# A change to a kernel

A Trainium2 kernel in Tile. Each change is traced through the code before it is run; then its result is given, and at the end why.

## The inputs

The reference program's inputs, by name, type and shape:

~~~text
x: float32 [4, 512, 256]
ctx_1024: float32 [4, 1601, 256]
L0_xattn_gamma_media: float32 [256]
L0_xattn_beta_media: float32 [256]
L0_xattn_gamma_lat: float32 [256]
L0_xattn_beta_lat: float32 [256]
L0_xattn_Wq: float32 [256, 1024]
L0_xattn_bq: float32 [1024]
L0_xattn_Wkv: float32 [256, 2048]
L0_xattn_bkv: float32 [2048]
L0_xattn_Wo: float32 [1024, 256]
L0_xattn_bo: float32 [256]
L0_ffn_w_router: float32 [256, 8]
L0_ffn_w1: float32 [8, 256, 1024]
L0_ffn_w2: float32 [8, 1024, 256]
L0_ffn_bias: float32 [1, 1, 256]
L1_xattn_Wq: float32 [256, 256]
L1_xattn_Wk: float32 [256, 256]
L1_xattn_Wv: float32 [256, 256]
L1_ffn_W1: float32 [8, 256, 1024]
L1_ffn_b1: float32 [8, 1024]
L1_ffn_W2: float32 [8, 1024, 256]
L1_ffn_b2: float32 [8, 256]
L1_ffn_Wr: float32 [256, 8]
L1_ffn_br: float32 [8]
~~~

## The kernel

This version passes the check below. Parts that the changes do not touch are left out, as marked.

~~~python
from contextlib import ExitStack, contextmanager
import concourse.bass as bass
import concourse.tile as tile
from concourse import mybir
from concourse._compat import with_exitstack
from concourse.masks import make_identity
F32 = mybir.dt.float32
I32 = mybir.dt.int32
AF = mybir.ActivationFunctionType
ALU = mybir.AluOpType
AX = mybir.AxisListType
PSUM = bass.MemoryType.PSUM
DRAM = bass.MemoryType.DRAM
P = 128
B, S, D = 4, 512, 256
M = 1601
NT = S // P
NX = B * NT
DC = D // P
# ... lines 20 to 24 left out
NM = -(-M // P)
TAIL = M - (NM - 1) * P
NB = -(-L // P)
# ... lines 28 to 30 left out
HG = P // DH1
E, FF = 8, 1024
FC = FF // P
CAP = 2 * B * S // E
SLOTS = E * CAP
HALF = CAP // 2
CT = HALF // P
NOWHERE = 65536.0
T = B * S
G = 256
GR = G // P
# ... lines 42 to 48 stand in the diff
WIDE = WB2 + FC
KV = DC * M + NM * D
assert KV >= 2 * WIDE - WB1
def rows_of(i, n, tail):
    return tail if i == n - 1 else P
@with_exitstack
def xattn_ffn_twice(ctx: ExitStack, tc: tile.TileContext, a: dict, out: bass.AP):
    nc = tc.nc
    @contextmanager
    def in_order(*engines):
        block = nc.cur_bb.bb
        start = len(block.instructions)
        yield
        assert nc.cur_bb.bb is block
        last = {}
        for k, ins in enumerate(block.instructions):
# ... lines 65 to 77 left out
    const = ctx.enter_context(tc.tile_pool(name="const", bufs=1))
    dram = ctx.enter_context(tc.tile_pool(name="dram", bufs=1, space=DRAM))
    ident = const.tile([P, P], F32, name="ident")
    make_identity(nc, ident)
# ... lines 82 to 88 left out
    def ln_moments(pool, src, n, tail=P, mv=None, some=None):
# ... lines 90 to 93 left out
        for i in some or range(n):
            r = rows_of(i, n, tail)
            st = pool.tile([P, 6], F32, tag="bnst", name="st")
            nc.vector.bn_stats(st[:r], src[:r, i, :])
            nc.vector.bn_aggr(mv[:r, i, :], st[:r])
# ... lines 99 to 107 left out
    def ln_scale(pool, mv, n, root=None):
# ... lines 109 to 111 left out
        nc.vector.tensor_tensor(t, rs, rs, ALU.mult)
        nc.vector.tensor_tensor(t, t, ve, ALU.mult)
        nc.vector.tensor_scalar(t, t, -0.5, 1.5, ALU.mult, ALU.add)
# ... lines 115 to 124 left out
    def transposed(psum, tag, dst, src, n):
        for c in range(DC):
            tp = psum.tile([P, 4, P], F32, tag=tag, name="tp")
# ... lines 128 to 136 left out
    rows_a = dram.tile([E * G, PAY], F32, name="rows_a")
# ... lines 138 to 157 left out
    before = const.tile([P, P], F32, name="before")
# ... lines 159 to 171 left out
    slot = [const.tile([P, NX], I32, name=f"slot{k}") for k in range(2)]
    wr = const.tile([P, DC, E], F32, name="wr")
    bias = const.tile([P, D], F32, name="bias")
    def route(b, rt, wide_rt, psum, tag):
# ... lines 176 to 187 left out
        def choose():
# ... lines 189 to 202 left out
            nc.vector.tensor_reduce(m, sc, AX.X, ALU.max)
            nc.vector.tensor_tensor(sc, sc, spread(m), ALU.subtract)
            nc.scalar.activation(sc, sc, AF.Exp)
            nc.vector.tensor_reduce(m, sc, AX.X, ALU.add)
            nc.vector.reciprocal(m, m)
            nc.vector.tensor_tensor(sc, sc, spread(m), ALU.mult)
            hot, chosen = [], []
            for k in range(2):
                pk, ck, hk, cand = prob[k][:, mine_b], small(f"c{k}"), wide(f"hot{k}"), wide("cand")
                nc.vector.tensor_reduce(pk, sc, AX.X, ALU.max)
                nc.vector.tensor_tensor(cand, sc, spread(pk), ALU.is_equal)
                nc.vector.scalar_tensor_tensor(cand, cand, -64.0, iota, ALU.mult, ALU.add)
                nc.vector.tensor_reduce(ck, cand, AX.X, ALU.min)
                nc.vector.tensor_tensor(hk, cand, spread(ck), ALU.is_equal)
                nc.vector.tensor_scalar(ck, ck, 64.0, None, ALU.add)
                if k == 0:
                    nc.vector.scalar_tensor_tensor(sc, hk, -4.0, sc, ALU.mult, ALU.add)
                hot.append(hk)
                chosen.append(ck)
# ... lines 222 to 236 left out
            for k in range(2):
                off, at, mine = small("off"), small("at"), wide("mine")
                nc.vector.tensor_tensor(mine, hot[k], ps, ALU.mult)
                nc.vector.tensor_reduce(off, mine, AX.X, ALU.add)
                nc.vector.scalar_tensor_tensor(at, chosen[k], float(CAP), off, ALU.mult, ALU.add)
                nc.vector.tensor_scalar(off, off, float(CAP), NOWHERE, ALU.is_ge, ALU.mult)
                nc.vector.tensor_tensor(at, at, off, ALU.add)
                nc.vector.tensor_copy(slot[k][:, mine_b], at)
        def send():
            for t in range(NT):
                for k in range(2):
                    j = b * NT + t
                    nc.gpsimd.indirect_dma_start(
                        out=slot_x[:, :],
                        out_offset=bass.IndirectOffsetOnAxis(ap=slot[k][:, j : j + 1], axis=0),
                        in_=xn[:, t, :],
                        in_offset=None,
                        bounds_check=SLOTS - 1,
                        oob_is_err=False,
                    )
        return [normalize, choose, send]
    def collect(b):
        got = []
        def one_of(t, k):
            j = b * NT + t
            g = gat.tile([P, D], F32, tag="g", name="g")
            nc.vector.memset(g, 0.0)
            nc.gpsimd.indirect_dma_start(
                out=g,
                out_offset=None,
                in_=slot_y[:, :],
                in_offset=bass.IndirectOffsetOnAxis(ap=slot[k][:, j : j + 1], axis=0),
                bounds_check=SLOTS - 1,
                oob_is_err=False,
            )
            got.append(g)
        return got, [lambda t=t, k=k: one_of(t, k) for t in range(NT) for k in range(2)]
    def add_collected(b, got, tiles=range(NT)):
        for t in tiles:
            for k in range(2):
                j = b * NT + t
                xs = x[b][:, t, :]
                nc.vector.scalar_tensor_tensor(
                    xs, got[2 * t + k], prob[k][:, j : j + 1], xs, ALU.mult, ALU.add
                )
    lane_i = brief.tile([P, 1], I32, name="lane_i")
    nc.gpsimd.iota(lane_i, pattern=[[0, 1]], base=0, channel_multiplier=1)
    lane = const.tile([P, 1], F32, name="lane")
    nc.vector.tensor_copy(lane, lane_i)
    number_i = brief.tile([P, NG], I32, name="number_i")
    nc.gpsimd.iota(number_i, pattern=[[1, NG]], base=0, channel_multiplier=0)
    number = const.tile([P, NG], F32, name="number")
    nc.vector.tensor_copy(number, number_i)
    brief_of.close()
    full = const.tile([P, T // G], F32, name="full")
    nc.vector.tensor_scalar(full, number[:, : T // G], float(G), None, ALU.mult)
    notafter = const.tile([P, E, E], F32, name="notafter")
    for e in range(E):
        nc.vector.memset(notafter[:, e, :], 0.0)
        nc.vector.memset(notafter[:, e, : e + 1], 1.0)
# ... lines 297 to 299 left out
    place_a = [const.tile([P, NX], I32, name=f"place_a{k}") for k in range(2)]
    place_b = [const.tile([P, NX], I32, name=f"place_b{k}") for k in range(2)]
# ... lines 302 to 310 left out
    def clear_rows(empty):
        for rows in (rows_a, rows_b):
            n = rows.shape[0]
            for i in range(0, n, 4 * P):
                some = rows[i : min(i + 4 * P, n), :]
                tc.keep_in_program_order(
                    nc.sync.dma_start(
                        some.rearrange("(p r) d -> p r d", p=P),
                        empty.unsqueeze(1).to_broadcast([P, some.shape[0] // P, PAY]),
                    )
                )
                yield
    def route2(b, two, psum, tag, first=0, n=NT):
        xb = x[b][:, first : first + n, :]
        pay = two.tile([P, n, PAY], F32, tag="pay", name="pay")
        mv = ln_moments(two, xb, n)
        root = ln_root(two, mv, n)
        yield
# ... lines 329 to 345 left out
        ps = psum.tile([P, n, E], F32, tag=tag, name="ps_l2")
# ... lines 347 to 361 left out
        lg, wb, keep, rest = wide("lg"), wide("wb"), wide("keep"), wide("rest")
# ... lines 363 to 395 left out
        ps = psum.tile([P, n, E], F32, tag=tag, name="ps_c2")
# ... lines 397 to 405 left out
        for k in range(2):
            off, place, at, out_of = small("off2"), wide("place"), small("at2"), small("out_of")
# ... lines 408 to 427 left out
        tp = psum.tile([P, 4, P], F32, tag=tag, name="tp_w")
# ... lines 429 to 445 left out
        for rows, at in ((rows_a, place_a), (rows_b, place_b))[b == B - 1 :]:
            for k in range(2):
                for t in range(n):
                    j = b * NT + first + t
                    nc.gpsimd.indirect_dma_start(
# ... lines 451 to 453 left out
                        in_offset=None,
# ... lines 455 to 458 left out
    with ExitStack() as st:
        w = st.enter_context(tc.tile_pool(name="a_w", bufs=1, side="right"))
        gone = st.enter_context(tc.tile_pool(name="a_gone", bufs=1, side="right"))
        rt = st.enter_context(tc.tile_pool(name="a_rt", bufs=1, side="right"))
        one = st.enter_context(tc.tile_pool(name="a_one", bufs=1))
        two = st.enter_context(tc.tile_pool(name="a_two", bufs=2))
        ps_s = st.enter_context(tc.tile_pool(name="a_ps_s", bufs=1, space=PSUM))
        ps_t = st.enter_context(tc.tile_pool(name="a_ps_t", bufs=2, space=PSUM))
        ps_o = st.enter_context(tc.tile_pool(name="a_ps_o", bufs=1, space=PSUM))
# ... lines 468 to 479 left out
        def load_ctx(b):
            t = gone.tile([P, NM, D], F32, tag="ctx", name="ctx_b")
            full = (NM - 1) * P
# ... lines 483 to 518 left out
        def keys_input(b, ctx_b):
            state = {}
# ... lines 521 to 524 left out
            def latents():
                state["lat"] = lat = gone.tile([P, NT, D], F32, tag="lat", name="lat")
# ... lines 527 to 534 left out
            def group(src, n0, n, col, gb, tail, total):
                for c in range(DC):
                    tp = ps_t.tile([P, 4, P], F32, tag="t", name="tp")
                    width = 0
# ... lines 539 to 545 left out
                    at = col
                    while at < col + width:
# ... lines 548 to 550 left out
                        of = flat[:, at - col : at - col + m]
                        if m <= 32:
                            to = kvin[:, c, c0, k, :m]
                        else:
                            to = kvin[:, c, c0 : c0 + m // 32, k, :]
                            of = of.rearrange("p (c i) -> p c i", i=32)
                        if c:
                            nc.scalar.activation(
# ... lines 559 to 562 left out
                                bias=gb[:, 1, c : c + 1],
# ... lines 564 to 571 left out
            def first(n0):
# ... lines 573 to 576 left out
                for i in range(n):
                    r = rows_of(n0 + i, NM, TAIL)
                    st = two.tile([P, 6], F32, tag="bnst", name="st")
# ... lines 580 to 584 left out
                for i in range(n):
                    r = rows_of(n0 + i, NM, TAIL)
                    of = ctx_b[:r, n0 + i, :]
# ... lines 588 to 590 left out
            if b == 0:
                steps = [latents, latents_again, lambda: group(state["lat"], 0, NT, 0, gbl, P, NT)]
# ... lines 593 to 607 left out
        def queries_keys(h):
# ... lines 609 to 624 left out
            def keys(k):
# ... lines 626 to 635 left out
                to = kT.rearrange("p (k j) -> p k j", k=4)
# ... lines 637 to 749 left out
        tiles = {}
# ... lines 751 to 755 left out
        for n in range(n_steps + 4):
# ... lines 757 to 787 left out
            if 1 <= n <= n_steps:
                p = (n - 1) // 2
                if n % 2:
                    tiles[p] = two.tile([P, NB, 2 * P], F32, tag="pT", name="pT")
# ... lines 792 to 797 left out
                    tiles[n // 2, "of"] = (inv, h, b, t // 2)
# ... lines 799 to 803 left out
            if 0 <= p < n_steps // 2:
                if part == 0:
                    tiles["ps"] = ps_o.tile([P, 2 * P], F32, tag="o", name="ps_o")
# ... lines 807 to 810 left out
                            tiles["ps"],
                            tiles[p],
                            v_of[part],
                            tiles[p, "of"][1],
# ... lines 815 to 822 left out
            if pieces and part == 1:
                tiles["oT"] = oT = two.tile([P, 2 * P], F32, tag="oT", name="oT")
                nc.scalar.copy(oT, tiles["ps"])
# ... lines 826 to 828 left out
    gat = ctx.enter_context(tc.tile_pool(name="gat", bufs=2 * NT))
    kvst = ctx.enter_context(ExitStack())
    kv1 = kvst.enter_context(tc.tile_pool(name="kv1", bufs=2))
    w1p = kvst.enter_context(tc.tile_pool(name="w1p", bufs=1))
# ... lines 833 to 838 left out
    cw = w1p.tile([P, DC * (M + 3 * D)], F32, name="cw")
# ... lines 840 to 843 left out
    def keys_values(psum, tag, b, evacuate=evacuate):
# ... lines 845 to 875 left out
        steps = [lambda j0=j0: some_keys(0, j0) for j0 in range(0, M, 512)]
# ... lines 877 to 927 left out
    rest = M // 512 * 512
# ... lines 929 to 933 left out
    def maxima(u, g):
# ... lines 935 to 938 left out
        at = 0
        for t, j0, n in pieces[g]:
            q0 = f * QH + t * P
            for i in range(HG):
                rows = slice(i * DH1, (i + 1) * DH1)
# ... lines 944 to 952 left out
        for pair in range(2):
            of = pss[pair][:, :, :at].rearrange("p i (t n) -> p t i n", n=n)
# ... lines 955 to 971 left out
        ps = banks["m"].tile([P, 2, QH], F32, tag="m", name="ps_r")
# ... lines 973 to 981 left out
    with ExitStack() as st:
        two = st.enter_context(tc.tile_pool(name="b_two", bufs=2, side="right"))
        rt = st.enter_context(tc.tile_pool(name="b_rt", bufs=1, side="right"))
        ps_h = st.enter_context(tc.tile_pool(name="b_ps_h", bufs=2, space=PSUM))
        ps_y = st.enter_context(tc.tile_pool(name="b_ps_y", bufs=1, space=PSUM))
        ps_t = st.enter_context(tc.tile_pool(name="b_ps_t", bufs=1, space=PSUM))
        ps_s = st.enter_context(tc.tile_pool(name="b_ps_s", bufs=2, space=PSUM))
        banks.update(s=ps_s, m=ps_t)
# ... lines 990 to 992 left out
        def fetched(e, half):
# ... lines 994 to 1000 left out
        def turned(e, half, sx, w1, w2):
            sxT = two.tile([P, DC, HALF], F32, tag="xT", name="sxT")
            tp = ps_t.tile([P, DC, CT, P], F32, tag="m", name="tp_x")
            for c in range(DC):
                for t in range(CT):
                    nc.tensor.transpose(tp[:, c, t, :], sx[:, t, c * P : (c + 1) * P], ident)
            nc.vector.tensor_copy(sxT, tp.rearrange("p c t q -> p c (t q)"))
            return e, half, sxT, w1, w2
        def hidden(e, half, sxT, w1, w2):
            hT = two.tile([P, FC, HALF], F32, tag="hT", name="hT")
            for f0 in range(0, FC, 2):
                ps = ps_h.tile([P, 2, HALF], F32, tag="h", name="ps_h")
                for f in range(2):
                    for c in range(DC):
                        nc.tensor.matmul(
                            ps[:, f, :],
                            lhsT=w1[:, c, (f0 + f) * P : (f0 + f + 1) * P],
                            rhs=sxT[:, c, :],
                            start=c == 0,
                            stop=c == DC - 1,
                        )
                nc.scalar.activation(hT[:, f0 : f0 + 2, :], ps, AF.Gelu_apprx_tanh)
            return e, half, hT, w2
# ... lines 1024 to 1037 left out
        def all_experts(half, beside):
            here = turned(*fetched(0, half))
            last = None
            for e in range(E):
# ... lines 1042 to 1045 left out
                if e + 1 < E:
                    here = turned(*fetched(e + 1, half))
# ... lines 1048 to 1052 left out
            assert next(beside, None) is None
        empty = rt.tile([P, PAY], F32, name="empty")
        nc.gpsimd.memset(empty, 0.0)
        nc.gpsimd.memset(empty[:, D : D + 1], NOWHERE)
        def clears():
            for e in range(E):
# ... lines 1059 to 1063 left out
                yield
            yield from clear_rows(empty)
        clear = clears()
        kvs = []
        def keys_first():
            normalize()
            yield
            choose()
            send()
            yield
            *kv, steps = keys_values(ps_s, "s", 0)
            kvs.append(kv)
            for k, f in enumerate(steps):
                f()
                if k % 2:
                    yield
        normalize, choose, send = route(B - 1, rt, soon, ps_t, "m")
        all_experts(0, keys_first())
        ps = ps_t.tile([P, 2, E], F32, tag="m", name="ps_r")
# ... lines 1083 to 1085 left out
        nc.vector.tensor_scalar(odd[:, 0, :], ps[:, 0, :], float(HALF), None, ALU.is_gt)
        nc.vector.tensor_scalar(odd[:, 1, :], ps[:, 1, :], float(HALF), None, ALU.is_lt)
        odds = rt.tile([P, 1], F32, name="odds")
        nc.vector.tensor_reduce(odds, odd.rearrange("p k e -> p (k e)"), AX.X, ALU.add)
        odds_i = rt.tile([P, 1], I32, name="odds_i")
        nc.vector.tensor_copy(odds_i, odds)
        again = nc.values_load(odds_i[0:1, 0:1], min_val=0, max_val=2 * E)
        with tc.If(again > 0):
            for half in range(2):
                for e in range(E):
                    results(*hidden(*turned(*fetched(e, half))))
        got0, steps = collect(0)
        for f in steps:
            f()
        def keys_next():
            *kv, steps = keys_values(ps_s, "s", 1)
            kvs.append(kv)
            for f in steps[:6]:
                f()
            yield
            add_collected(0, got0)
            for k, f in enumerate(steps[6:]):
                f()
                if k % 3 == 2:
                    yield
            begin(0)
            for _ in queries(0, qTs[0]):
                yield
            load_queries(0)
            for g in range(len(pieces)):
                maxima(0, g)
                yield
            negated(0)
# ... lines 1119 to 1124 stand in the diff
        six = st.enter_context(tc.tile_pool(name="c_six", bufs=6))
        ps_s = st.enter_context(tc.tile_pool(name="c_ps_s", bufs=3, space=PSUM))
        ps_o = st.enter_context(tc.tile_pool(name="c_ps_o", bufs=1, space=PSUM))
        ps_m = st.enter_context(tc.tile_pool(name="c_ps_m", bufs=1, space=PSUM))
        banks.update(s=ps_s, m=ps_m)
        keyed = [one.tile([P, 2, M], F32, name=f"keyed{o}") for o in range(DC)]
        of_ones = ones[:, 0:1].to_broadcast([P, M])
        for t in keyed:
            nc.scalar.activation(t[:, 0], of_ones, AF.Copy, scale=in_row[:, 0:1])
            nc.vector.tensor_scalar(t[:, 1], of_ones, in_row[:, 0:1], None, ALU.mult)
# ... lines 1135 to 1143 left out
        sums = {}
        def weights(u, j):
            b, o, f = units[u]
            r = rows_of(j, NM, TAIL)
            ps = ps_s.tile([P, 2, 512], F32, tag="s", name="ps_w")
# ... lines 1149 to 1158 left out
            if j in (0, by_pool[0]):
                pT = two.tile([P, 2, 512], F32, tag=f"sum{k}", name=f"sum{k}")
                sums[u, k] = pT
# ... lines 1162 to 1165 left out
        def add_weights(u, j, pT):
# ... lines 1167 to 1169 left out
            r = rows_of(j, NM, TAIL)
            to = sums[u, k][:r]
            (nc.gpsimd if k else nc.vector).tensor_tensor(to, to, pT[:r], ALU.add)
        def weigh(u, j, pT, ps):
            b, o, f = units[u]
            r = rows_of(j, NM, TAIL)
            for i in range(HG):
                h = o * HG + i
                pair, s = divmod(i, 2)
                nc.tensor.matmul(
# ... lines 1180 to 1183 left out
                    stop=j == NM - 1,
                )
        def closing(u, ps):
# ... lines 1187 to 1189 left out
            yield
            ps = ps_m.tile([P, QH], F32, tag="m", name="ps_n")
            for k in range(2):
                for i in range(HG):
                    pair, s = divmod(i, 2)
                    nc.tensor.matmul(
                        ps[i * DH1 : (i + 1) * DH1, :],
                        lhsT=ones[:, :DH1],
                        rhs=sums[u, k][:, s, pair * QH : (pair + 1) * QH],
# ... lines 1199 to 1201 left out
            by = one.tile([P, QH], F32, tag="by", name="by")
            nc.scalar.copy(by, ps)
            yield
            ps = ps_m.tile([P, 2 * P + 2 * HG], F32, tag="m", name="tp_o")
            tp, tot = ps[:, : 2 * P], ps[:, 2 * P :]
            for t in range(2):
                nc.tensor.transpose(tp[:, t * P : (t + 1) * P], oT[:, t * P : (t + 1) * P], ident)
                nc.tensor.matmul(
                    tot[:, t * HG : (t + 1) * HG],
                    lhsT=by[:, t * P : (t + 1) * P],
                    rhs=ident[:, ::DH1],
# ... lines 1213 to 1217 left out
            got = one.tile([P, 2 * HG, DH1], F32, tag="got", name="got")
            nc.vector.tensor_tensor(
                got,
                tp.rearrange("p (h d) -> p h d", d=DH1),
                inv.unsqueeze(2).to_broadcast([P, 2 * HG, DH1]),
                ALU.mult,
            )
            xs = x[b][:, 2 * f : 2 * f + 2, o * P : (o + 1) * P]
            nc.vector.tensor_tensor(
                xs, xs, got.rearrange("p (t h) d -> p t (h d)", t=2), ALU.add
            )
        n_units, per_batch = len(units), 4 * NM
        at = {}
        first_weights = []
        def load_first_weights():
            gs = []
            for i in range(0, WB1, D):
                g = gat.tile([P, D], F32, tag="g", name="w_g")
                nc.sync.dma_start(g, a["wall"][:P, i : i + D])
                gs.append(g)
            t = kv1.tile([P, KV], F32, tag="kv", name="w_kv")
# ... lines 1239 to 1250 stand in the diff
            for k in range(count):
                put(step + k * every, lambda: next(gen, None))
        for u in range(1, n_units):
            put(NM * u - 5, lambda u=u: negated(u))
            put(NM * u - 4, lambda u=u: to_row(u))
            put(NM * u - 12, lambda u=u: load_queries(u))
        for b in range(B):
            s0 = per_batch * b
            if b:
                put(s0 - 10, lambda b=b: load_keys(b, 0))
                put(s0, lambda b=b: load_keys(b, 1))
                spread(s0 + 10, route2(b - 1, one, ps_s, "s"), 2, 24)
            if b + 1 < B:
                put(s0 + 1, lambda b=b: begin(b + 1))
                got, steps = collect(b + 1)
                for k, f in enumerate(steps):
                    put(s0 + 1 + k, f)
                for t in range(NT):
                    put(
                        s0 + 14 + 2 * t,
                        lambda b=b, got=got, t=t: add_collected(b + 1, got, (t,)),
                    )
                def later(b=b):
                    yield from queries(b + 1, qTs[b + 1])
                spread(s0 + 22, later(), 2, 5)
            if 1 <= b and b + 1 < B:
                def projected(b=b):
                    *kv, steps = keys_values(ps_s, "s", b + 1, nc.scalar.copy)
                    kvs.append(kv)
                    yield
                    for f in steps:
                        f()
# ... lines 1283 to 1288 stand in the diff
        for g in range(3):
            maxima(1, g)
        ahead = {}
        for u in range(1, n_units):
            for g in range(len(pieces)):
                step = NM * u - 6 - NM + 2 * g
                if step >= 0 or g >= 3:
                    ahead.setdefault(max(step, 0) // 2, []).append((u, g))
        held = []
        for step in range(0, NM * n_units + 10, 2):
            fresh = []
            for k in range(step, step + 2):
                u, j = divmod(k, NM)
                if u < n_units:
                    fresh.append((u, j, weights(u, j)))
                if k == step:
                    for g in ahead.pop(step // 2, ()):
                        maxima(*g)
            for h in held:
                add_weights(*h)
            for uw, jw, pT in held:
# ... lines 1310 to 1312 left out
                if jw == NM - 1:
                    ending = closing(uw, ps_of)
                    next(ending)
                    put(step + 4, lambda ending=ending: next(ending))
                    put(step + 6, lambda ending=ending: next(ending, None))
            for k in range(step, step + 2):
                for f in at.pop(k, []):
                    f()
            held = fresh
        assert not at and not ahead, (sorted(at), sorted(ahead))
    soonst.close()
    with ExitStack() as st:
        one = st.enter_context(tc.tile_pool(name="d_one", bufs=1))
# ... lines 1326 to 1354 stand in the diff
            if e < len(first_weights):
                w = first_weights[e]
            else:
                t = room(e)
                tc.keep_in_program_order(
                    nc.sync.dma_start(t, a["wall"][e * P : (e + 1) * P, :])
                )
                w = columns(t)
            def share_of(to, weights):
# ... lines 1364 to 1397 stand in the diff
            for f in range(FC):
                nc.tensor.matmul(
                    ps,
                    lhsT=hT[:, f, r * P : (r + 1) * P],
                    rhs=w(WB1 + f * D, D),
                    start=f == 0,
                    stop=f == FC - 1,
                )
            return ps
        flat_out = out.rearrange("b s d -> (b s) d")
        def add_out(y, to, n=T):
            nc.gpsimd.indirect_dma_start(
                out=flat_out[:n, :],
                out_offset=bass.IndirectOffsetOnAxis(ap=to, axis=0),
                in_=y,
                in_offset=None,
                bounds_check=n - 1,
                oob_is_err=False,
# ... lines 1416 to 1424 stand in the diff
            return t.unsqueeze(at).to_broadcast(shape)
        def table():
            ps = ps_t.tile([P, 2, E], F32, tag="t", name="ps_n")
            for k, t in enumerate((taken2, taken_a)):
                nc.tensor.matmul(ps[:, k, :], lhsT=ones, rhs=t, start=True, stop=True)
            ps_x = ps_t.tile([P, NX], F32, tag="t", name="ps_x")
# ... lines 1431 to 1500 stand in the diff
                )
                rows.append(got)
            t = room(k)
            nc.gpsimd.indirect_dma_start(
# ... lines 1505 to 1517 stand in the diff
            yield from route2(B - 1, two, ps_t, "t")
            yield from table()
# ... lines 1520 to 1562 stand in the diff
                    nc.vector.memset(acc, 0.0)
                    for r in range(GR):
                        j = b * NT + t0 + r
                        got = spare.tile([P, PAY], F32, tag=f"rows{r}", name=f"again{r}")
                        nc.vector.memset(got, 0.0)
                        for of, at in ((rows_a, place_a), (rows_b, place_b)):
                            nc.gpsimd.indirect_dma_start(
                                out=got,
                                out_offset=None,
                                in_=of[:, :],
                                in_offset=bass.IndirectOffsetOnAxis(
                                    ap=at[0][:, j : j + 1], axis=0
                                ),
                                bounds_check=of.shape[0] - 1,
                                oob_is_err=False,
                            )
                        rows.append(got)
                    xT = turned(rows, spare)
                    for e in range(E):
                        t = room(2 + e % 2)
                        nc.sync.dma_start(t, a["wall"][e * P : (e + 1) * P, :])
                        w = columns(t)
                        hT = hidden(w, xT, spare)
                        for r in range(GR):
                            ps = second(w, hT, r)
                            nc.vector.scalar_tensor_tensor(
                                acc[:, r, :],
                                ps,
                                extra[:, b * NT + t0 + r, e : e + 1],
                                acc[:, r, :],
                                ALU.mult,
                                ALU.add,
                            )
                    for r in range(GR):
# ... lines 1597 to 1602 stand in the diff
        return np.ascontiguousarray(np.asarray(v).reshape(-1, P).T)
    g = {k: np.asarray(v) for k, v in inputs.items()}
    bkv = g["L0_xattn_bkv"]
    a = {
        "x": g["x"],
        "ctx": g["ctx_1024"],
        "ctxT": g["ctx_1024"].transpose(0, 2, 1),
        "gamma_media": by_partition(g["L0_xattn_gamma_media"]),
        "beta_media": by_partition(g["L0_xattn_beta_media"]),
        "gamma_lat": by_partition(g["L0_xattn_gamma_lat"]),
# ... lines 1613 to 1623 left out
        "bias": g["L0_ffn_bias"].reshape(D),
        "wqT": g["L1_xattn_Wq"].T,
        "wkT": g["L1_xattn_Wk"].T,
        "wvT": g["L1_xattn_Wv"].T,
        "wall": np.concatenate(
            [
                g["L1_ffn_W1"].reshape(E, DC, P, FF).transpose(0, 2, 1, 3).reshape(E * P, WB1),
                g["L1_ffn_W2"].reshape(E, FC, P, D).transpose(0, 2, 1, 3).reshape(E * P, FC * D),
                g["L1_ffn_b1"].reshape(E, FC, P).transpose(0, 2, 1).reshape(E * P, FC),
            ],
            axis=1,
# ... lines 1635 to 1640 left out
def kernel(**inputs):
# ... lines 1642 to 1645 left out
    for name, v in _laid_out(inputs).items():
        full = f"in_{name}_dram"
        arrays[full] = v
        aps[name] = nc.dram_tensor(
            full, v.shape, mybir.dt.from_np(v.dtype), kind="ExternalInput"
# ... lines 1651 to 1656 left out
~~~

## The check

Each version is built for the chip and then run in the instruction-level simulator with its race detector on. The run must end, and the outputs must be finite and agree with the reference within bounds. A version can fail by a data race, a semaphore race, a deadlock, NaN or inf, wrong values, a read of memory that it has not written, or a refusal by the build. The simulator fills memory that was never written with NaN and refuses most reads of bytes that still belong to an earlier tile. Tile gives a tile its slot at its first write; tiles of one tag take their slots in the order in which the code first writes them, while other ready work may be reordered; a deadlock over slots is found when the kernel is built.

## Change 1, to the kernel above

~~~diff
--- before.py
+++ after.py
@@ -42,7 +42,9 @@
 PLACES = T + G
 ROWS = E * PLACES
 NG = (2 * T - 2 * G + E * (G - 1)) // G
-SURE = 13
+SURE = [True, True, False] * 3 + [True, True, True, False]
+SURE_LONG = sum(SURE)
+SURE_SHORT = len(SURE) - SURE_LONG
 PAY = D + 1 + E
 WB1 = DC * FF
 WB2 = WB1 + FC * D
@@ -1119,6 +1121,27 @@
             to_row(0)
         all_experts(1, keys_next())
         assert next(clear, None) is None
+    def turned_rows(rows, xT, tp):
+        for c in range(DC):
+            for r, some in enumerate(rows):
+                nc.tensor.transpose(tp[:, c, r, :], some[:, c * P : (c + 1) * P], ident)
+        nc.vector.tensor_copy(xT, tp.rearrange("p c r q -> p c (r q)"))
+    def hidden_some(w, xT, hT, f0, ps):
+        n = xT.shape[-1]
+        for f in range(2):
+            for c in range(DC):
+                at = c * FF + (f0 + f) * P
+                nc.tensor.matmul(
+                    ps[:, f, :n],
+                    lhsT=w(at, P),
+                    rhs=xT[:, c, :],
+                    start=c == 0,
+                    stop=c == DC - 1,
+                )
+        for f in range(2):
+            nc.scalar.activation(
+                hT[:, f0 + f, :], ps[:, f, :n], AF.Gelu, bias=w(WB2 + f0 + f, 1)
+            )
     with ExitStack() as st:
         one = st.enter_context(tc.tile_pool(name="c_one", bufs=1))
         two = st.enter_context(tc.tile_pool(name="c_two", bufs=2))
@@ -1239,12 +1262,26 @@
             rest = t[:, WIDE:]
             nc.sync.dma_start(rest[:, : WIDE - WB1], a["wall"][:P, WB1:])
             nc.sync.dma_start(t[:, :WIDE], a["wall"][P : 2 * P, :])
-            nc.sync.dma_start(cw[:, :WIDE], a["wall"][2 * P : 3 * P, :])
             def first(i, n):
                 return gs[i // D][:, i % D : i % D + n] if i < WB1 else rest[:, i - WB1 : i - WB1 + n]
             first_weights.append(first)
             first_weights.append(lambda i, n: t[:, i : i + n])
-            first_weights.append(lambda i, n: cw[:, i : i + n])
+        first_rows = []
+        first_h = cw[:, : FC * G].rearrange("p (f q) -> p f q", f=FC)
+        first_x = cw[:, FC * G : (FC + DC) * G].rearrange("p (c q) -> p c q", c=DC)
+        def load_first_rows():
+            for r in range(2 * GR):
+                at = (FC + DC) * G + r * PAY
+                got = cw[:, at : at + PAY]
+                nc.sync.dma_start(got, rows_a[r * P : (r + 1) * P, :])
+                first_rows.append(got)
+        def turn_first():
+            ps = ps_s.tile([P, DC, GR, 2 * P], F32, tag="s", name="tp_f")
+            turned_rows(first_rows[:GR], first_x, ps.rearrange("p c r q -> p (c r q)")[:, : 2 * G].rearrange("p (c r q) -> p c r q", c=DC, r=GR))
+        def first_layer(fs):
+            for f0 in fs:
+                ps = ps_s.tile([P, 2, 512], F32, tag="s", name="ps_f")
+                hidden_some(first_weights[0], first_x, first_h, f0, ps)
         def put(step, *fs):
             at.setdefault(step, []).extend(fs)
         def spread(step, gen, every=1, count=8):
@@ -1283,6 +1320,10 @@
                         yield
                 spread(s0 + 2, projected(), 2, 16)
         put(per_batch * (B - 1) + 4, load_first_weights)
+        put(NM * n_units - 6, load_first_rows)
+        put(NM * n_units - 2, turn_first)
+        put(NM * n_units + 2, lambda: first_layer(range(0, FC // 2, 2)))
+        put(NM * n_units + 5, lambda: first_layer(range(FC // 2, FC, 2)))
         load_keys(0, 0)
         load_keys(0, 1)
         ordered = st.enter_context(in_order(*computing))
@@ -1326,29 +1367,29 @@
         two = st.enter_context(tc.tile_pool(name="d_two", bufs=2))
         three = st.enter_context(tc.tile_pool(name="d_three", bufs=3))
         new = st.enter_context(tc.tile_pool(name="d_new", bufs=1))
-        five = st.enter_context(tc.tile_pool(name="d_five", bufs=5))
+        eight = st.enter_context(tc.tile_pool(name="d_eight", bufs=8))
         ps_h = st.enter_context(tc.tile_pool(name="d_ps_h", bufs=3, space=PSUM))
         ps_y = st.enter_context(tc.tile_pool(name="d_ps_y", bufs=2, space=PSUM))
         ps_t = st.enter_context(tc.tile_pool(name="d_ps_t", bufs=2, space=PSUM))
         spare = st.enter_context(tc.tile_pool(name="d_spare", bufs=1))
         def told(rows, share_of):
-            to = five.tile([P, GR], I32, tag="to", name="to")
-            share = five.tile([P, GR], F32, tag="share", name="share")
-            for r in range(GR):
-                nc.vector.tensor_copy(to[:, r : r + 1], rows[r][:, D : D + 1])
-                share_of(share[:, r : r + 1], rows[r][:, D + 1 :])
-            return rows, to, share
+            to = eight.tile([P, GR], I32, tag="to", name="to")
+            share = eight.tile([P, GR], F32, tag="share", name="share")
+            for r, some in enumerate(rows):
+                nc.vector.tensor_copy(to[:, r : r + 1], some[:, D : D + 1])
+                share_of(share[:, r : r + 1], some[:, D + 1 :])
+            return to, share
         def room(k):
+            if k % 4 == 0:
+                return cw[:, :WIDE]
             if k % 4 == 2:
-                return cw[:, :WIDE]
-            if k % 4 == 3:
                 return new.tile([P, WIDE], F32, tag="w", name="w_e")
             return kv1.tile([P, KV], F32, tag="kv", name="w_e")[:, :WIDE]
         def columns(t):
             return lambda i, n: t[:, i : i + n]
         def first_tile(e):
-            rows = []
-            for r in range(GR):
+            rows = first_rows[e * GR : (e + 1) * GR]
+            for r in range(len(rows), GR):
                 got = three.tile([P, PAY], F32, tag=f"rows{r}", name=f"rows{r}")
                 nc.sync.dma_start(got, rows_a[e * G + r * P : e * G + (r + 1) * P, :])
                 rows.append(got)
@@ -1364,34 +1405,16 @@
                 nc.vector.tensor_copy(to, weights[:, e : e + 1])
             return w, rows, share_of
         def turned(rows, two=two):
-            xT = two.tile([P, DC, G], F32, tag="xT2", name="xT2")
-            tp = ps_t.tile([P, DC, GR, P], F32, tag="t", name="tp2")
-            for c in range(DC):
-                for r in range(GR):
-                    nc.tensor.transpose(tp[:, c, r, :], rows[r][:, c * P : (c + 1) * P], ident)
-            nc.vector.tensor_copy(xT, tp.rearrange("p c r q -> p c (r q)"))
+            n = len(rows)
+            xT = two.tile([P, DC, G], F32, tag="xT2", name="xT2")[:, :, : n * P]
+            tp = ps_t.tile([P, DC, n, P], F32, tag="t", name="tp2")
+            turned_rows(rows, xT, tp)
             return xT
         def hidden(w, xT, two=two):
-            hT = two.tile([P, FC, G], F32, tag="hT2", name="hT2")
+            n = xT.shape[-1]
+            hT = two.tile([P, FC, G], F32, tag="hT2", name="hT2")[:, :, :n]
             for f0 in range(0, FC, 2):
-                ps = ps_h.tile([P, 2, G], F32, tag="h", name="ps_h2")
-                for f in range(2):
-                    for c in range(DC):
-                        at = c * FF + (f0 + f) * P
-                        nc.tensor.matmul(
-                            ps[:, f, :],
-                            lhsT=w(at, P),
-                            rhs=xT[:, c, :],
-                            start=c == 0,
-                            stop=c == DC - 1,
-                        )
-                for f in range(2):
-                    nc.scalar.activation(
-                        hT[:, f0 + f, :],
-                        ps[:, f, :],
-                        AF.Gelu,
-                        bias=w(WB2 + f0 + f, 1),
-                    )
+                hidden_some(w, xT, hT, f0, ps_h.tile([P, 2, G], F32, tag="h", name="ps_h2"))
             return hT
         def second(w, hT, r):
             ps = ps_y.tile([P, D], F32, tag="y", name="ps_y2")
@@ -1416,9 +1439,9 @@
                 compute_op=ALU.add,
             )
         def results(w, to, share, hT, n=T):
-            for r in range(GR):
+            for r in range(hT.shape[-1] // P):
                 ps = second(w, hT, r)
-                y = five.tile([P, D], F32, tag=f"y{r}", name=f"y{r}")
+                y = eight.tile([P, D], F32, tag=f"y{r}", name=f"y{r}")
                 nc.vector.tensor_scalar(y, ps, share[:, r : r + 1], None, ALU.mult)
                 add_out(y, to[:, r : r + 1], n)
         def bc(t, shape, at):
@@ -1431,70 +1454,97 @@
             nc.tensor.matmul(ps_x, lhsT=ones, rhs=over, start=True, stop=True)
             count = one.tile([P, 2, E], F32, name="count")
             nc.vector.tensor_copy(count, ps)
-            counts = one.tile([P, 2], F32, name="counts")
-            nc.vector.tensor_reduce(counts[:, 1:], ps_x, AX.X, ALU.add)
+            counts = one.tile([P, 4], F32, name="counts")
+            nc.vector.tensor_reduce(counts[:, 3:], ps_x, AX.X, ALU.add)
             yield
             skip = one.tile([P, E], F32, name="skip")
             nc.vector.tensor_scalar(skip, count[:, 1, :], float(G), None, ALU.min)
             rest = one.tile([P, E], F32, name="rest")
             nc.vector.tensor_tensor(rest, count[:, 0, :], skip, ALU.subtract)
             steps = one.tile([P, E, T // G], F32, name="steps")
+            beyond_p = one.tile([P, E], F32, name="beyond_p")
+            nc.vector.tensor_scalar(beyond_p, rest, -float(P), None, ALU.add)
             nc.vector.tensor_tensor(
-                steps, bc(rest, [P, E, T // G], 2), bc(full, [P, E, T // G], 1), ALU.is_gt
+                steps, bc(beyond_p, [P, E, T // G], 2), bc(full, [P, E, T // G], 1), ALU.is_gt
             )
             tiles = one.tile([P, E], F32, name="tiles")
             nc.vector.tensor_reduce(tiles, steps, AX.X, ALU.add)
-            upto = one.tile([P, E], F32, name="upto")
-            sums = one.tile([P, E, E], F32, name="sums")
-            nc.vector.tensor_tensor(sums, bc(tiles, [P, E, E], 1), notafter, ALU.mult)
-            nc.vector.tensor_reduce(upto, sums, AX.X, ALU.add)
-            nc.vector.tensor_copy(counts[:, :1], upto[:, E - 1 :])
+            behind = one.tile([P, E], F32, name="behind")
+            nc.vector.scalar_tensor_tensor(behind, tiles, float(G), skip, ALU.mult, ALU.add)
+            short = one.tile([P, E], F32, name="short")
+            nc.vector.tensor_tensor(short, count[:, 0, :], behind, ALU.is_gt)
             yield
-            past = one.tile([P, NG, E], F32, name="past")
-            nc.vector.tensor_tensor(
-                past, bc(number, [P, NG, E], 2), bc(upto, [P, NG, E], 1), ALU.is_ge
-            )
-            which = one.tile([P, NG], F32, name="which")
-            nc.vector.tensor_reduce(which, past, AX.X, ALU.add)
-            w_at = one.tile([P, NG], F32, name="w_at")
-            w_idx = one.tile([P, NG], I32, name="w_idx")
-            nc.vector.tensor_scalar(w_at, which, float(E - 1), float(P), ALU.min, ALU.mult)
-            nc.vector.tensor_scalar(w_at, w_at, lane[:, 0:1], None, ALU.add)
-            nc.vector.tensor_copy(w_idx, w_at)
-            mine = one.tile([P, NG, E], F32, name="mine2")
-            nc.vector.tensor_scalar(mine, past, -1.0, 1.0, ALU.mult, ALU.add)
-            nc.vector.tensor_tensor(mine[:, :, 1:], mine[:, :, 1:], past[:, :, : E - 1], ALU.mult)
-            yield
-            spent = one.tile([P, NG, E], F32, name="spent")
-            x_at = one.tile([P, NG], F32, name="x_at")
-            nc.vector.tensor_tensor(spent, past, bc(tiles, [P, NG, E], 1), ALU.mult)
-            nc.vector.tensor_reduce(x_at, spent, AX.X, ALU.add)
-            nc.vector.tensor_tensor(x_at, number, x_at, ALU.subtract)
-            held = one.tile([P, NG], F32, name="held")
-            nc.vector.tensor_scalar(held, which, float(E), float(G), ALU.is_lt, ALU.mult)
-            nc.vector.tensor_tensor(x_at, x_at, held, ALU.mult)
-            nc.vector.tensor_tensor(spent, mine, bc(skip, [P, NG, E], 1), ALU.mult)
-            nc.vector.tensor_reduce(held, spent, AX.X, ALU.add)
-            nc.vector.tensor_tensor(x_at, x_at, held, ALU.add)
-            nc.vector.scalar_tensor_tensor(x_at, which, float(PLACES), x_at, ALU.mult, ALU.add)
-            nc.vector.tensor_scalar(x_at, x_at, lane[:, 0:1], None, ALU.add)
-            x_idx = one.tile([P, GR, NG], I32, name="x_idx")
-            nc.vector.tensor_copy(x_idx[:, 0, :], x_at)
-            for r in range(1, GR):
-                nc.vector.tensor_scalar(x_at, x_at, float(P), None, ALU.add)
-                nc.vector.tensor_copy(x_idx[:, r, :], x_at)
-            state.update(mine=mine, w_idx=w_idx, x_idx=x_idx, counts=counts)
+            for k, (of, n, width, places) in enumerate(
+                ((tiles, NG, GR, skip), (short, E, 1, behind))
+            ):
+                def two_dim(name, n=n, k=k):
+                    return one.tile([P, n], F32, name=f"{name}{k}")
+                upto = two_dim("upto", E)
+                sums = one.tile([P, E, E], F32, name=f"sums{k}")
+                nc.vector.tensor_tensor(sums, bc(of, [P, E, E], 1), notafter, ALU.mult)
+                nc.vector.tensor_reduce(upto, sums, AX.X, ALU.add)
+                nc.vector.tensor_copy(counts[:, k + 1 : k + 2], upto[:, E - 1 :])
+                past = one.tile([P, n, E], F32, name=f"past{k}")
+                nc.vector.tensor_tensor(
+                    past, bc(number[:, :n], [P, n, E], 2), bc(upto, [P, n, E], 1), ALU.is_ge
+                )
+                which = two_dim("which")
+                nc.vector.tensor_reduce(which, past, AX.X, ALU.add)
+                yield
+                w_at = two_dim("w_at")
+                w_idx = one.tile([P, n], I32, name=f"w_idx{k}")
+                nc.vector.tensor_scalar(w_at, which, float(E - 1), float(P), ALU.min, ALU.mult)
+                nc.vector.tensor_scalar(w_at, w_at, lane[:, 0:1], None, ALU.add)
+                nc.vector.tensor_copy(w_idx, w_at)
+                mine = one.tile([P, n, E], F32, name=f"mine2{k}")
+                nc.vector.tensor_scalar(mine, past, -1.0, 1.0, ALU.mult, ALU.add)
+                nc.vector.tensor_tensor(
+                    mine[:, :, 1:], mine[:, :, 1:], past[:, :, : E - 1], ALU.mult
+                )
+                yield
+                spent = one.tile([P, n, E], F32, name=f"spent{k}")
+                x_at, held = two_dim("x_at"), two_dim("held")
+                nc.vector.tensor_tensor(spent, mine, bc(places, [P, n, E], 1), ALU.mult)
+                nc.vector.tensor_reduce(x_at, spent, AX.X, ALU.add)
+                if k == 0:
+                    ahead = two_dim("ahead")
+                    nc.vector.tensor_tensor(spent, past, bc(of, [P, n, E], 1), ALU.mult)
+                    nc.vector.tensor_reduce(ahead, spent, AX.X, ALU.add)
+                    nc.vector.tensor_tensor(ahead, number, ahead, ALU.subtract)
+                    nc.vector.tensor_scalar(held, which, float(E), float(G), ALU.is_lt, ALU.mult)
+                    nc.vector.tensor_tensor(ahead, ahead, held, ALU.mult)
+                    nc.vector.tensor_tensor(x_at, x_at, ahead, ALU.add)
+                nc.vector.scalar_tensor_tensor(
+                    x_at, which, float(PLACES), x_at, ALU.mult, ALU.add
+                )
+                nc.vector.tensor_scalar(x_at, x_at, lane[:, 0:1], None, ALU.add)
+                x_idx = one.tile([P, width, n], I32, name=f"x_idx{k}")
+                nc.vector.tensor_copy(x_idx[:, 0, :], x_at)
+                for r in range(1, width):
+                    nc.vector.tensor_scalar(x_at, x_at, float(P), None, ALU.add)
+                    nc.vector.tensor_copy(x_idx[:, r, :], x_at)
+                state[k == 0] = (mine, w_idx, x_idx)
+                yield
+            more = one.tile([P, 2], F32, name="more")
+            for k, sure in enumerate((SURE_LONG, SURE_SHORT)):
+                nc.vector.tensor_scalar(
+                    more[:, k : k + 1], counts[:, k + 1 : k + 2], float(sure), None, ALU.is_gt
+                )
+            nc.vector.tensor_tensor(counts[:, :1], more[:, :1], more[:, 1:], ALU.add)
+            nc.vector.tensor_tensor(counts[:, :1], counts[:, :1], counts[:, 3:], ALU.add)
+            state["counts"] = counts
         state = {}
-        def further_tile(i, k, three=three):
+        def further_tile(i, k, long):
+            mine, w_idx, x_idx = state[long]
             rows = []
-            for r in range(GR):
+            for r in range(GR if long else 1):
                 got = three.tile([P, PAY], F32, tag=f"rows{r}", name=f"rows{r}")
                 nc.gpsimd.indirect_dma_start(
                     out=got,
                     out_offset=None,
                     in_=rows_b[:, :],
                     in_offset=bass.IndirectOffsetOnAxis(
-                        ap=state["x_idx"][:, r, i : i + 1], axis=0
+                        ap=x_idx[:, r, i : i + 1], axis=0
                     ),
                     bounds_check=ROWS + G - 1,
                     oob_is_err=False,
@@ -1505,13 +1555,13 @@
                 out=t,
                 out_offset=None,
                 in_=a["wall"],
-                in_offset=bass.IndirectOffsetOnAxis(ap=state["w_idx"][:, i : i + 1], axis=0),
+                in_offset=bass.IndirectOffsetOnAxis(ap=w_idx[:, i : i + 1], axis=0),
                 bounds_check=E * P - 1,
                 oob_is_err=False,
             )
             def share_of(to, weights):
                 of = two.tile([P, E], F32, tag="told", name="told")
-                nc.vector.tensor_tensor(of, weights, state["mine"][:, i, :], ALU.mult)
+                nc.vector.tensor_tensor(of, weights, mine[:, i, :], ALU.mult)
                 nc.vector.tensor_reduce(to, of, AX.X, ALU.add)
             return columns(t), rows, share_of
         def routing():
@@ -1520,43 +1570,44 @@
         rest = routing()
         fetched = [first_tile(0), first_tile(1)]
         more = [lambda e=e: first_tile(e) for e in range(2, E)]
-        more += [lambda i=i: further_tile(i, E + i) for i in range(SURE)]
-        more.append(lambda: further_tile(SURE, E + SURE, spare))
+        for k, long in enumerate(SURE):
+            i = sum(long == other for other in SURE[:k])
+            more.append(lambda i=i, k=k, long=long: further_tile(i, E + k, long))
         def ready(w, rows, share_of):
-            return (w, turned(rows), *told(rows, share_of)[1:])
+            return (w, turned(rows), *told(rows, share_of))
+        n = E + len(SURE)
         last = None
+        w, rows, share_of = fetched.pop(0)
+        here = (w, None, *told(rows, share_of))
         next(rest)
-        here = ready(*fetched.pop(0))
-        for i in range(E + SURE):
+        for i in range(n):
             w, xT, to, share = here
-            hT = hidden(w, xT)
-            for _ in range(2):
+            hT = hidden(w, xT) if i else first_h
+            for _ in range(3):
                 next(rest, None)
             if more:
                 fetched.append(more.pop(0)())
-            if i + 1 < E + SURE:
+            if i + 1 < n:
                 here = ready(*fetched.pop(0))
             next(rest, None)
             if last:
                 results(*last)
             next(rest, None)
             last = (w, to, share, hT, T - S if i < E else T)
-            if i == E + SURE - 3:
-                counts_i = one.tile([P, 2], I32, name="counts_i")
+            if i == n - 3:
+                counts_i = one.tile([P, 4], I32, name="counts_i")
                 tc.keep_in_program_order(nc.vector.tensor_copy(counts_i, state["counts"]))
         results(*last)
         assert next(rest, None) is None
-        n_tiles = nc.values_load(counts_i[0:1, 0:1], min_val=0, max_val=NG)
-        ties = nc.values_load(counts_i[0:1, 1:2], min_val=0, max_val=E * T)
-        def beyond(i, fetched=None):
+        def count_of(k, most):
+            return nc.values_load(counts_i[0:1, k : k + 1], min_val=0, max_val=most)
+        def beyond(n_tiles, i, most, long):
             with tc.If(n_tiles > i):
-                w, xT, to, share = ready(*(fetched or further_tile(i, 2 + i % 2)))
+                w, xT, to, share = ready(*further_tile(i, 2 + i % 2, long))
                 results(w, to, share, hidden(w, xT))
-                if i + 1 < NG:
-                    beyond(i + 1)
-        assert (E + SURE) % 4 < 2
-        beyond(SURE, fetched.pop())
-        with tc.If(ties > 0):
+                if i + 1 < most:
+                    beyond(n_tiles, i + 1, most, long)
+        def ties():
             for b in range(B):
                 for t0 in range(0, NT, GR):
                     rows, acc = [], spare.tile([P, GR, D], F32, tag="acc", name="acc")
@@ -1597,6 +1648,11 @@
                         to = spare.tile([P, 1], I32, tag="to", name="to_t")
                         nc.vector.tensor_copy(to, rows[r][:, D : D + 1])
                         add_out(acc[:, r, :], to)
+        with tc.If(count_of(0, 2 + E * T) > 0):
+            beyond(count_of(1, NG), SURE_LONG, NG, True)
+            beyond(count_of(2, E), SURE_SHORT, E, False)
+            with tc.If(count_of(3, E * T) > 0):
+                ties()
 def _laid_out(inputs):
     import numpy as np
     def by_partition(v):
~~~

### Trace

1. Diff in order.
 - `SURE` becomes a list of 13 flags: `SURE_LONG` 9, `SURE_SHORT` 4.
 - New helpers `turned_rows` and `hidden_some`.
 - The third first-weight load into `cw` goes. `cw` now carries `first_h`, `first_x` and four row tiles, filled at steps `NM * n_units - 6`, `-2`, `+2`, `+5`, with PSUM tag `s`.
 - Pool `five` becomes `eight`; `told`, `room`, `first_tile`, `turned`, `hidden` and `results` take variable row counts.
 - `table` builds long and short tile lists, and `counts` grows to four columns.
 - The main loop starts from `first_h`; the tail sits under one outer `If`.

2. Layout inside `cw`. D=256, E=8, so PAY=265; M=1601, so `cw` has 2*(1601+768)=4738 columns. `first_h` takes 0..2047, `first_x` 2048..2559, rows r=0..3 start at 2560+265r and end at 3620. All fit, none overlap. WIDE=2048+2048+8=4104 also fits.

3. Is `cw` free at step 202? NM=13, per_batch=52, and 4 units per batch over 4 batches gives 16 units, 208 steps. The removed line loaded `cw` at step 156+4=160 in the passing version. The last projection is queued at 104+2 in 16 pieces of 2 (to 136), and `later` for batch 3 from 126 to 134. A write at 202 is later still, and Tile orders it after tracked readers.

4. Are the rows complete when read? `nc.sync.dma_start(got, rows_a[r * P : (r + 1) * P, :])` runs at 202. rows_a is scattered by `route2(b - 1, ...)`; for b=3 that is batch 2, spread from 166 by 2 with up to 24 calls, so to 212. The list at 202 already holds call k=18, put earlier, so 19 calls precede the load. If `route2` needed more for its scatters to `rows_a`, the load would miss some of batch 2's rows and tokens of experts 0 and 1 would be lost with finite wrong values. Dependency tracking would not repair that, since the scatter would then be the later access. The number of yields in `route2` stands in lines left out (329-445 and 455-458), so this stays open.

5. A bound on those yields, from the old code. At i=6 the first `further_tile` needed `state["x_idx"]` after 1+6*4+2=27 calls, with three yields of `table` in front, so `route2(B-1)` yields at most 23 times. That form scatters only to rows_b, half as often. The bound does not settle step 4.

6. Row index. `first_tile(e)` read `e * G + r * P`; G=256, GR=2, so r=0..3 of the new load is e=0 (rows 0, 128) and e=1 (256, 384). `first_rows[e * GR : (e + 1) * GR]` gives them back; e=2 gives an empty list and loads both.

7. `turn_first` at 206. The tile [P,2,2,256] is 4 KiB, the same as [P,2,512] of tag `s`; three of them are six banks, plus one each for `c_ps_o` and `c_ps_m`. The first 512 columns are one bank, viewed as c=2, r=2, q=128, which is what `turned_rows` indexes. `first_layer` writes `ps[:, f, :256]`, f in separate banks, each group opened with `start=c == 0` and closed before the next. Pieces at 210 and 213 cover f0=0,2 and 4,6. The loop reaches k=217, so nothing stays in `at`. ScalarE drains each tile before it is needed again, so no slot cycle shows.

8. Weights for that layer. `first` reads `gs[i // D]`, at most 128 columns inside a 256-column piece; bias index 4096+f gives `rest` column 2048+f, below 2056. Both are loaded at 160.

9. Slots by hand in the main loop. Trip i fetches tile i+2. Tiles 2 `new`, 3 `kv`, 4 `cw`, 5 `kv`, 6 `new`, 7 `kv`, 8 `cw`. Tile 4 overwrites `cw` at i=2; `first_h` is last read by `results` at i=1, expert 1's rows by `ready` at i=0. Tile 5 takes the `w_kv` slot at i=3; expert 1's last use is `results` at i=2. A middle trip: tile 10 into `new` at i=8, tile 6 finished at i=7. Last: tile 20 (8+12) into `cw` at i=18, tile 16 finished at i=17. No later reader remains, so no slot deadlock.

10. Are `state` entries there in time? `state[True]` comes after four yields of `table`. At i=6, 1+30+3=34 calls have gone, against at most 23+5=28. The first short tile is SURE[2] at i=8, 44 calls, against 23+8=31. `counts` is read at i=18. All closed.

11. Tile arithmetic. `beyond_p` = rest-128. rest=100: no long, one short. rest=200: one long, `behind` past the count, no short. rest=300: one long and a short of 44. rest=400: 272 exceeds 0 and 256, two long, no short. Every row is covered once. Excess tiles get which=8, `mine` zero, x_at=8*PLACES+lane, in the spare G rows of rows_b that `clear_rows` fills; their target is NOWHERE and is dropped.

12. Partial tiles. Short: one row tile, `told` writes column 0 only, `hT.shape[-1] // P` is 1, so `results` reads column 0 only. `xT` and `hT` are sliced to 128 and written there in full. No unwritten bytes are read.

13. Tags. `two_dim` names carry k; `sums`, `past`, `mine2`, `spent`, `w_idx` and `x_idx` do too. In `const`, `slot0` and `slot1` share bufs=1 by name alone, so without a `tag=` distinct names mean distinct slots.

14. `counts`: column 3 from `ps_x`, 1 and 2 in the loop, 0 as the sum; all written before the copy. The tail: `count_of(0, 2 + E * T) > 0` holds exactly when any inner branch would run. `beyond` goes from 9 to 20 and 4 to 7, with rooms `new` and `kv`, and their earlier users are finished. `ties` allocates as before.

15. Space. `eight` adds 3*2*1 KiB for `y0` and `y1`, and the second list under 2 KiB. The total cannot be formed because much of the allocation is left out; growth is about 8 KiB against 208 KiB usable. PSUM in the last block is unchanged.

16. Weighing. No printed line leads to a failure. The riskiest new access is the read of rows_a at 202. No printed line closes it; its position after 19 of 24 calls is what it rests on, and wrong values would be the result if the scatters of `route2` to `rows_a` run longer. Space comes second. The rest closes on printed lines, so a pass is the more likely outcome.

Verdict before the run: it passes the check (chance of passing: 66 in 100).

### Result

The version passed the check.

## Why change 1 passed

A near version deadlocked:

~~~text
DeadlockException: Deadlock detected!
Tile r_g_15959 (needed by I-15960, InstDMACopy from kernel.py::1275) is waiting for a slot of tag 'g' of pool 'gat' (bufs=8); all of that tag's slots are held by w_g_15003, w_g_15005, w_g_15007, w_g_15009, w_g_15011, w_g_15013, w_g_15015, w_g_15017.
If the tiles on a line above must be live at the same time, raise bufs= for their tag or give some of them another tag.
  line 1708, in kernel: with tile.TileContext(nc) as tc:
~~~

From that version to this one:

~~~diff
--- before.py
+++ after.py
@@ -262,5 +262,5 @@
         def one_of(t, k):
             j = b * NT + t
-            g = gat.tile([P, PAY], F32, tag="g", name="g")[:, :D]
+            g = gat.tile([P, D], F32, tag="g", name="g")
             nc.vector.memset(g, 0.0)
             nc.gpsimd.indirect_dma_start(
@@ -1256,5 +1256,5 @@
             gs = []
             for i in range(0, WB1, D):
-                g = gat.tile([P, PAY], F32, tag="g", name="w_g")[:, :D]
+                g = gat.tile([P, D], F32, tag="g", name="w_g")
                 nc.sync.dma_start(g, a["wall"][:P, i : i + D])
                 gs.append(g)
@@ -1272,5 +1272,6 @@
         def load_first_rows():
             for r in range(2 * GR):
-                got = gat.tile([P, PAY], F32, tag="g", name="r_g")
+                at = (FC + DC) * G + r * PAY
+                got = cw[:, at : at + PAY]
                 nc.sync.dma_start(got, rows_a[r * P : (r + 1) * P, :])
                 first_rows.append(got)
~~~

The likeliest place to break was where the four row tiles live. `gs` holds eight pieces of tag `g` (`range(0, WB1, D)`: 2048/256), and `gat` has `2 * NT` = 8 slots. Those pieces are read by `first_layer` at steps 210 and 213, through `first`. That work also needs `first_x`, which `turn_first` builds from `first_rows` at 206. The rows loaded at 202 that `turn_first` reads therefore must not wait for one of these eight `g` slots.

The line that keeps this right is `got = cw[:, at : at + PAY]`. `cw` is one tile of `w1p` that already has its memory, so no new slot is asked for. Columns 2560 to 3619 lie inside its 4738 and clear of `first_h` and `first_x`.

The near version took `gat.tile([P, PAY], F32, tag="g", name="r_g")` instead. Its message names `r_g_15959` waiting while eight `w_g` tiles hold every slot. Those slots free only after matmuls that read `first_x`, which needs the `r_g` rows: a cycle found at build, so no program resulted. The message gives the waiter and holders; the rest of the cycle is read from the code.

The rule comes from the message and the language: tiles of one tag share `bufs` slots until their last accesses, reads or writes, finish.

On a chip. No chip run of this version is shown, and a pass in the simulator leaves that open.

The trace in hindsight. The pass came for mostly sound reasons, but the trace did not count tag `g` of `gat`, where the near version failed. Step 2 ("All fit, none overlap") and step 3 carried the real protection, the placement in `cw`; step 8 noted that `gs` is read, without its eight slots. Step 14 is false where it says that `ties` allocates as before: its `room(2 + e % 2)` gave `cw` and `new`, and after the change to `room` it gives `new` and a `kv` slot. Step 1 wrongly lists `room` among the functions that take variable row counts; only its choice of place changed. Steps 4 and 5 rest on left-out yields of `route2`. The pass is consistent with the load having missed no row that the inputs tested needed, and settles the space sum left open in step 15. Step 7's closing on slots spoke of tag `s` in PSUM and argued from ScalarE's draining without a count of live tiles; `tp_f` is drained on VectorE, by `nc.vector.tensor_copy` in `turned_rows`.

To carry over. When a change loads new tiles late while earlier tiles of a tag are still unread, count that tag's slots and ask whether the readers that free them need the new tiles; a slice of an existing tile needs no slot.
